# A change to a kernel

A Trainium2 kernel in raw Bass. Each change is traced through the code before it is run; then its result is given, and at the end why.

## The inputs

From the reference program:

~~~python
kernel_name = 'mk_gnn_preln_d1_gnn_r8_954763'
_drawn_inputs = setup_inputs
def setup_inputs(seed: int=0):
    np.random.seed(seed)
    _w = jnp.asarray
    def _rec_inputs():
        import jax
        import jax.numpy as jnp
        _gk = jax.random.key(seed)
        x = -0.000202 + 1 * jax.random.normal(jax.random.fold_in(_gk, 1), (12500, 128), jnp.float32)
        src = jax.random.randint(jax.random.fold_in(_gk, 2), (400000,), 0, 12500, jnp.int32)
        dst = jax.random.randint(jax.random.fold_in(_gk, 3), (400000,), 0, 12500, jnp.int32)
        _o = jnp.argsort(dst, stable=True)
        src = src[_o]
        dst = dst[_o]
        return (x, src, dst)
    x, src, dst = _rec_inputs()
    def _L0_gnn_setup():
        import jax, jax.numpy as jnp
        import numpy as np
        N_NODES = 6250
        N_EDGES = 100000
        DIM = 128
        BN_EPS = 1e-05
        key = jax.random.key(seed)
        ks = jax.random.split(key, 12)
        d = DIM
        s = 1.0 / np.sqrt(d)
        x = jax.random.normal(ks[0], (N_NODES, d), dtype=jnp.float32)
        edge_index = jax.random.randint(ks[1], (2, N_EDGES), 0, N_NODES, dtype=jnp.int64)
        W_msg = jax.random.uniform(ks[2], (d, d), jnp.float32, -s, s)
        b_msg = jax.random.uniform(ks[3], (d,), jnp.float32, -s, s)
        sa = 1.0 / np.sqrt(2 * d)
        W_att = jax.random.uniform(ks[4], (2 * d, 1), jnp.float32, -sa, sa)
        b_att = jax.random.uniform(ks[5], (1,), jnp.float32, -sa, sa)
        W_ih = jax.random.uniform(ks[6], (3 * d, d), jnp.float32, -s, s)
        b_ih = jax.random.uniform(ks[7], (3 * d,), jnp.float32, -s, s)
        W_hh = jax.random.uniform(ks[8], (3 * d, d), jnp.float32, -s, s)
        b_hh = jax.random.uniform(ks[9], (3 * d,), jnp.float32, -s, s)
        gamma = jnp.ones((d,), jnp.float32)
        beta = jnp.zeros((d,), jnp.float32)
        return {'x': x, 'edge_index': edge_index, 'W_msg': W_msg, 'b_msg': b_msg, 'W_att': W_att, 'b_att': b_att, 'W_ih': W_ih, 'b_ih': b_ih, 'W_hh': W_hh, 'b_hh': b_hh, 'gamma': gamma, 'beta': beta}
    _L0_gnn_all = _L0_gnn_setup()
    _L0_gnn_in = {k: v for k, v in _L0_gnn_all.items() if k in ('W_msg', 'b_msg', 'W_att', 'b_att', 'W_ih', 'b_ih', 'W_hh', 'b_hh', 'gamma', 'beta')}
    del _L0_gnn_all
    return {'x': x, 'src': src, 'dst': dst, 'L0_gnn_W_msg': _L0_gnn_in['W_msg'], 'L0_gnn_b_msg': _L0_gnn_in['b_msg'], 'L0_gnn_W_att': _L0_gnn_in['W_att'], 'L0_gnn_b_att': _L0_gnn_in['b_att'], 'L0_gnn_W_ih': _L0_gnn_in['W_ih'], 'L0_gnn_b_ih': _L0_gnn_in['b_ih'], 'L0_gnn_W_hh': _L0_gnn_in['W_hh'], 'L0_gnn_b_hh': _L0_gnn_in['b_hh'], 'L0_gnn_gamma': _L0_gnn_in['gamma'], 'L0_gnn_beta': _L0_gnn_in['beta']}
def setup_inputs(seed=0):
    import zlib
    import numpy as np
    out = dict(_drawn_inputs(seed))
    spreads = {'L0_gnn_gamma': (1.0, 0.2), 'L0_gnn_beta': (0.0, 0.1)}
    factors = {'L0_gnn_b_ih': 4.688, 'L0_gnn_b_hh': 4.889}
    for name, (base, spread) in spreads.items():
        noise = np.random.default_rng([zlib.crc32(name.encode()), seed]).standard_normal(out[name].shape)
        drawn = base * np.exp(spread * noise) if base else spread * noise
        out[name] = jnp.asarray(drawn.astype(out[name].dtype))
    for name, factor in factors.items():
        out[name] = (out[name] * factor).astype(out[name].dtype)
    return out
~~~

## The kernel

This version passes the check below. Parts that the changes do not touch are left out, as marked.

~~~python
from contextlib import ExitStack
import concourse.bass as bass
from concourse import mybir
F32 = mybir.dt.float32
I32 = mybir.dt.int32
U32 = mybir.dt.uint32
ALU = mybir.AluOpType
ACT = mybir.ActivationFunctionType
AX_X = mybir.AxisListType.X
ENGINE = mybir.EngineType
P = 128
SLOTS = 16
RING = 4
LAG = 2
CHUNK = 512
TPC = CHUNK // P
PER_TURN = 4
EPS = 1e-5
BOUNDED = "node ids and counts of blocks: 0 to the number of nodes by their definition"
def up(n, m):
    return -(-n // m) * m
def tiles_of(width):
    return [(j, min(P, width - j * P)) for j in range(-(-width // P))]
def earlier(turn, j, k):
    return (j - k, turn + 1) if j >= k else (j - k + SLOTS, turn)
def buffer_free(turn, j):
    if j + 1 >= RING:
        return turn * SLOTS + (j + 1 - RING)
    return 0 if isinstance(turn, int) else turn * SLOTS - (RING - 1 - j)
def uses(turn, b, ring):
    return turn * (PER_TURN // ring) + b // ring
def back(turn, b, k):
    return (turn, b - k) if b >= k else (turn - 1, b - k + PER_TURN)
def wait_reuse(engine, semaphore, times):
    if not (isinstance(times, int) and times == 0):
        engine.wait_ge(semaphore, times)
def gnn_program(nc, x, src, dst, W_msg, b_msg, W_att, b_att, W_ih, b_ih, W_hh, b_hh, gamma, beta, out):
    NODES, D = x.shape
    EDGES = src.shape[0]
    assert D == P and EDGES % P == 0
    TILES = EDGES // P
    ROWS = next(r for r in range(P, 0, -1) if TILES % r == 0)
    COLS = TILES // ROWS
    STEPS = up(TILES, SLOTS)
    TURNS = STEPS // SLOTS
    EXTRA = up((NODES - 1) // P, SLOTS)
    EXTRA_TURNS = EXTRA // SLOTS
    assert EXTRA <= P and 0 < TILES % SLOTS
    RAW = TURNS // 2
    WHOLE = TILES // SLOTS
    ROW = D + 1
    PAD = NODES + P
    CHUNKS = -(-NODES // CHUNK)
    LAST = NODES - (CHUNKS - 1) * CHUNK
    FULL_TURNS = (CHUNKS - 1) // PER_TURN
    assert PER_TURN * PER_TURN == SLOTS and TURNS % 2 == 0 and PER_TURN * (CHUNKS - 1) < RAW <= PER_TURN * CHUNKS
    assert (CHUNKS - 1) % PER_TURN == 0 and FULL_TURNS > 2
    assert COLS == CHUNKS
    BLOCKS = -(-NODES // P)
    LAST_BLOCK = NODES - (BLOCKS - 1) * P
    table = nc.dram_tensor("node_table", (NODES, ROW), F32, kind="Internal").ap()
    hT_dram = nc.dram_tensor("hT_spill", (P, NODES), F32, kind="Internal").ap()
    early_x_dram = nc.dram_tensor("early_x", (RAW * P, D), F32, kind="Internal").ap()
    early_rows_dram = nc.dram_tensor("early_rows", (RAW * P, ROW), F32, kind="Internal").ap()
    ex_starts_dram = nc.dram_tensor("extra_starts", (EXTRA, 1), I32, kind="Internal").ap()
    def early_of(c):
        return RAW - c * PER_TURN if isinstance(c, int) and c == CHUNKS - 1 else PER_TURN
    def width_of(c):
        return LAST if isinstance(c, int) and c == CHUNKS - 1 else CHUNK
    with ExitStack() as ctx:
        def sb(name, shape, dt=F32):
            return ctx.enter_context(nc.sbuf_tensor(name, shape, dt))
        def sem(name):
            return ctx.enter_context(nc.semaphore(name))
        def sems(name, n):
            return [sem(f"{name}{i}") for i in range(n)]
        ident = sb("ident", [P, P])
        ones = sb("ones", [P, P])
        before = sb("before", [P, P])
# ... lines 80 to 129 left out
        gate_ring = sb("gate_ring", [P, RING, P])
# ... lines 131 to 148 left out
        ps = ctx.enter_context(nc.psum_tensor("ps", [P, 8, 512], F32))
        def ps_rows(b, j):
            return ps[:, 2 + 2 * b + j // 2, (j % 2) * 256:(j % 2) * 256 + ROW]
        def ps_slot(j):
            return ps[:, j % RING, 0:P]
        R_SUM, Z_SUM, I_N, H_N = (slice(g * P, (g + 1) * P) for g in range(4))
# ... lines 155 to 188 left out
        idx_ready = sems("idx_ready", SLOTS // RING)
        gathered = sems("gathered", SLOTS)
        summed = sems("summed", SLOTS)
        gates_ready = sem("gates_ready")
        masks_ready = sem("masks_ready")
        steps_added = sem("steps_added")
# ... lines 195 to 224 left out
        ex_idx_first = sem("ex_idx_first")
        h_loaded = sem("h_loaded")
        block_free = sem("block_free")
        gru_summed = sem("gru_summed")
        r_done = sem("r_done")
        z_gate_done = sem("z_gate_done")
        gru_line = sem("gru_line")
        u_done = sem("u_done")
        n_done = sem("n_done")
        agg_complete = sem("agg_complete")
        x_back = sem("x_back")
        bn_line = sem("bn_line")
        bn_std = sem("bn_std")
        y_done = sems("y_done", 2)
        y_turned = sems("y_turned", 2)
        o_done = sems("o_done", 4)
        o_stored = sems("o_stored", 4)
        HALF = SLOTS // 2
        def window_starts(turn, j, engine):
            _, values = nc.values_load_multi_w_load_instructions(
                starts_all[0:1, bass.ds(turn * SLOTS + j, HALF)], engines=[engine],
                min_val=0, max_val=NODES, skip_runtime_bounds_check_because=BOUNDED)
            return list(values)
        def complete_blocks(turn, engine):
            _, (complete,) = nc.values_load_multi_w_load_instructions(
                complete_all[0:1, bass.ds(turn, 1)], engines=[engine], min_val=0, max_val=NODES,
                skip_runtime_bounds_check_because=BOUNDED)
            return complete
        def any_extra(eng, engine):
            _, (total,) = nc.values_load_multi_w_load_instructions(
                more_all[0:1, 0:1], engines=[engine], min_val=0, max_val=EXTRA,
                skip_runtime_bounds_check_because=BOUNDED)
            register = eng.alloc_register(f"extra_steps_{engine.name}")
            eng.reg_mov(register, total)
            return eng.If_ne(register, 0)
        block = ctx.enter_context(nc.Block())
        @block.sync
        def _(sp):
            def load_x(turn, b):
                c = PER_TURN * turn + b
                wait_reuse(sp, z_done[b], turn)
                if width_of(c) == CHUNK:
                    sp.dma_start(xbuf[:, b, :, :], x[bass.ds(c * CHUNK, CHUNK), :].rearrange("(t p) d -> p t d", p=P)
                                 ).then_inc(x_loaded[b], 16)
                else:
                    for j, n in tiles_of(LAST):
                        sp.dma_start(xbuf[0:n, b, j, :], x[c * CHUNK + j * P:c * CHUNK + j * P + n, :]
                                     ).then_inc(x_loaded[b], 16)
            def load_edges(turn, b):
                c = PER_TURN * turn + b
                done = uses(turn, b, 2) - 1
                for made in (src_made, dst_made):
                    wait_reuse(sp, made[b % 2], max(done, 0) if isinstance(turn, int) else done)
                for i, edges in enumerate((src, dst)):
                    sp.dma_start(edge_int[:, b, i, :], edges.rearrange("(p c e) -> p c e", c=COLS, e=P)[
                        :, bass.ds(c, 1), :].rearrange("p o e -> p (o e)")).then_inc(edges_loaded[b], 16)
            def store_h(turn, b):
                c = PER_TURN * turn + b
                sp.wait_ge(h_done[b % 2], uses(turn, b, 2) + 1)
                sp.dma_start(hT_dram[:, bass.ds(c * CHUNK, width_of(c))], hbuf[:, b % 2, 0:width_of(c)]
                             ).then_inc(h_stored[b % 2], 16)
            def store_early(turn, b):
                c = PER_TURN * turn + b
                n = early_of(c)
                sp.wait_ge(early_gathered[b], 16 * (PER_TURN * turn + n))
                sp.dma_start(early_x_dram[bass.ds(c * PER_TURN * P, n * P), :].rearrange("(t p) d -> p t d", p=P),
                             row_ring[:, b * PER_TURN:b * PER_TURN + n, 0:D]).then_inc(early_stored[b], 16)
            def store_rows(turn, b):
                c = PER_TURN * turn + b
                sp.wait_ge(rows_done[b % 2], uses(turn, b, 2) + 1)
                if width_of(c) == CHUNK:
                    sp.dma_start(table[bass.ds(c * CHUNK, CHUNK), :].rearrange("(t p) d -> p t d", p=P),
                                 rows_out[:, b % 2, :, :]).then_inc(table_stored[b % 2], 16)
                else:
                    for j, n in tiles_of(LAST):
                        sp.dma_start(table[c * CHUNK + j * P:c * CHUNK + j * P + n, :],
                                     rows_out[0:n, b % 2, j, :]).then_inc(table_stored[b % 2], 16)
# ... lines 302 to 315 left out
            sp.dma_start(ex_int[0:WHOLE - RAW, 0, :], src[0:WHOLE * SLOTS * P].rearrange("(t s e) -> t s e", s=SLOTS, e=P)[
                RAW:WHOLE, SLOTS - 1, :]).then_inc(early_src_loaded, 16)
            for b in range(3):
                if b:
# ... lines 320 to 360 left out
            def load_x_again(c, n):
                sp.dma_start(x_again[0:n, bass.ds(c, 1), :].rearrange("p o d -> p (o d)"),
                             x[bass.ds(c * P, n), :]).then_inc(x_back, 16)
# ... lines 364 to 373 left out
            def store_out(turn, b):
                c = PER_TURN * turn + b
                sp.wait_ge(o_done[b], turn + 1)
                if width_of(c) == CHUNK:
                    sp.dma_start(out[bass.ds(c * CHUNK, CHUNK), :].rearrange("(t p) d -> p t d", p=P),
                                 xbuf[:, b, :, :]).then_inc(o_stored[b], 16)
                else:
                    for j, n in tiles_of(LAST):
                        sp.dma_start(out[c * CHUNK + j * P:c * CHUNK + j * P + n, :], xbuf[0:n, b, j, :]
                                     ).then_inc(o_stored[b], 16)
# ... lines 384 to 391 left out
        def _(pool):
# ... lines 393 to 397 left out
            nc.gpsimd.iota(lane_p[:, :], [[0, 1]], base=0, channel_multiplier=1,
                           allow_small_or_imprecise_dtypes=True).then_inc(consts_made, 1)
            pool.wait_ge(consts_made, 5)
            nc.gpsimd.affine_select(out=ident[:, :], in_=ones[:, :], compare_op=ALU.is_equal, fill=0.0, base=0,
                                    pattern=[[1, P]], channel_multiplier=-1).then_inc(consts_made, 1)
            nc.gpsimd.affine_select(out=before[:, :], in_=ones[:, :], compare_op=ALU.is_gt, fill=0.0, base=0,
                                    pattern=[[1, P]], channel_multiplier=-1).then_inc(consts_made, 1)
            nc.gpsimd.memset(src_cols[:, TILES:], 0.0).then_inc(consts_made, 1)
            nc.gpsimd.memset(dst_cols[:, TILES:], -1.0).then_inc(consts_made, 1)
            nc.gpsimd.memset(starts_all[:, TILES:], NODES).then_inc(consts_made, 1)
            nc.gpsimd.memset(ex_f[0:RAW, 0, :], 0.0).then_inc(consts_made, 1)
            def gather_early(turn, b):
                c = PER_TURN * turn + b
                pool.wait_ge(early_idx_ready, c + 1)
                wait_reuse(pool, early_stored[b], 16 * turn)
                pool.sem_inc(waits_passed, 1)
                for i in range(b * PER_TURN, b * PER_TURN + early_of(c)):
                    nc.gpsimd.indirect_dma_start(
                        row_ring[:, i, 0:D], None, x,
                        bass.IndirectOffsetOnAxis(ap=idx_ring[:, i:i + 1], axis=0)).then_inc(early_gathered[b], 16)
            for b in range(PER_TURN):
                gather_early(0, b)
            with pool.Fori(1, FULL_TURNS) as turn:
                for b in range(PER_TURN):
                    gather_early(turn, b)
            gather_early(FULL_TURNS, 0)
            last_stores = 16 * (CHUNKS // 2 + len(tiles_of(LAST)))
            def gather(j):
                nc.gpsimd.indirect_dma_start(
                    row_ring[:, j, :], None, table,
                    bass.IndirectOffsetOnAxis(ap=idx_ring[:, j:j + 1], axis=0)).then_inc(gathered[j], 16)
            def steps(turn, slots):
                for j in range(slots):
                    pool.wait_ge(table_stored[0], last_stores)
                    pool.wait_ge(idx_ready[j // RING], turn)
                    pool.wait_ge(summed[j], turn)
                    gather(j)
            pool.wait_ge(table_stored[0], last_stores)
            pool.wait_ge(table_stored[1], 16 * (CHUNKS // 2))
            for b in range(PER_TURN):
                pool.wait_ge(early_stored[b], 16 * (FULL_TURNS + (b == 0)))
            for j in range(SLOTS):
                pool.wait_ge(idx_first, 1)
                gather(j)
            with pool.Fori(1, RAW) as turn:
                steps(turn, SLOTS)
            with pool.Fori(RAW, TURNS) as turn:
                steps(turn, SLOTS - 1)
            pool.wait_ge(more_totalled, 2)
            with any_extra(pool, ENGINE.Pool):
                pool.wait_ge(ex_idx_made, 1)
                for i, edges in enumerate((src, dst)):
                    nc.gpsimd.indirect_dma_start(
                        ex_int[0:EXTRA, i, :], None, edges.rearrange("(t e) -> t e", e=P),
                        bass.IndirectOffsetOnAxis(ap=ex_idx[0:EXTRA, :], axis=0)).then_inc(ex_gathered, 16)
                pool.wait_ge(ex_idx_first, 1)
                with pool.Fori(TURNS, TURNS + EXTRA_TURNS) as turn:
                    steps(turn, SLOTS)
        @block.scalar
        def _(act):
            def iteration(turn, b):
                c = PER_TURN * turn + b
                known = isinstance(turn, int)
                r = b % 2
                if not known or c < CHUNKS:
                    n = early_of(c)
                    wait_reuse(act, early_gathered[b], 16 * PER_TURN * turn)
                    nc.scalar.copy(idx_ring[:, b * PER_TURN:b * PER_TURN + n],
                                   early_cols[:, bass.ds(c * PER_TURN, n)]).then_inc(early_idx_ready, 1)
                if not known or 0 <= c - 2 < CHUNKS:
                    w = width_of(c - 2)
                    act.wait_ge(z_turned[r], uses(turn, b, 2))
                    if not known or c >= 4:
                        act.wait_ge(h_stored[r], 16 * (uses(turn, b, 2) - 1))
                        act.wait_ge(rows_summed[r], uses(turn, b, 2) - 1)
                    nc.scalar.activation(hbuf[:, r, 0:w], ps[:, r, 0:w], ACT.Relu).then_inc(h_done[r], 1)
                if not known or 0 <= c - 3 < CHUNKS:
                    d, w = c - 3, width_of(c - 3)
                    act.wait_ge(score_summed, d + 1)
                    nc.scalar.activation(dst_score[:, bass.ds(d * CHUNK, w)], ps[:, 6, 0:w], ACT.Identity,
                                         bias=b_att_all[:, 0:1]).then_inc(score_done, 1)
                if not known or 0 <= c - 2 < CHUNKS:
                    d = c - 2
                    act.wait_ge(edges_turned, d + 1)
                    for i, cols in enumerate((src_cols, dst_cols)):
                        last = nc.scalar.copy(cols[:, 0:TILES].rearrange("e (p c) -> e c p", c=COLS)[:, bass.ds(d, 1), :],
                                              ps[:, 7, i * P:i * P + ROWS].unsqueeze(1))
                    last.then_inc(edges_kept, 1)
                if not known or c < CHUNKS:
                    act.wait_ge(edges_loaded[b], 32 * (turn + 1))
                    wait_reuse(act, edges_turned, max(c - 1, 0) if known else c - 1)
                    nc.scalar.copy(edge_f[:, r, 0, :], edge_int[:, b, 0, :]).then_inc(src_made[r], 1)
                    n = len(tiles_of(width_of(c)))
# ... lines 491 to 515 left out
            for b in range(PER_TURN):
                act.wait_ge(early_gathered[b], 16 * (PER_TURN * FULL_TURNS + (early_of(CHUNKS - 1) if b == 0 else 0)))
            nc.scalar.copy(idx_ring[:, :], src_cols[:, 0:SLOTS]).then_inc(idx_first, 1)
            act.wait_ge(complete_made, 1)
            act.wait_ge(score_done, CHUNKS + 1)
            def gate(turn, j, start, landed, times):
                act.wait_ge(landed, 16 * times)
                if j % RING == RING - 1:
                    first = j + 1 - RING
                    nc.scalar.copy(idx_ring[:, first:j + 1], src_cols[:, bass.ds((turn + 1) * SLOTS + first, RING)]
                                   ).then_inc(idx_ready[j // RING], 1)
                wait_reuse(act, masks_ready, buffer_free(turn, j))
                nc.scalar.activation(gate_ring[:, j % RING, :], dst_score[:, bass.ds(start, P)], ACT.Sigmoid,
                                     bias=row_ring[:, j, D:ROW]).then_inc(gates_ready, 1)
            def gru_rz(c, w):
                act.wait_ge(gru_summed, c + 1)
                nc.scalar.activation(r_blk[:, 0:w], ps[:, 7, R_SUM][:, 0:w], ACT.Sigmoid, bias=b_rz[:, 0:1]
                                     ).then_inc(r_done, 1)
                nc.scalar.activation(z_blk[:, 0:w], ps[:, 7, Z_SUM][:, 0:w], ACT.Sigmoid, bias=b_rz[:, 1:2]
                                     ).then_inc(z_gate_done, 1)
            def gru_n(c, w):
                act.wait_ge(u_done, c + 1)
                nc.scalar.activation(n_blk[:, 0:w], t_blk[:, 0:w], ACT.Tanh, bias=b_gates[:, 2:3]).then_inc(n_done, 1)
# ... lines 539 to 541 left out
            def early_load(turn):
                wait_reuse(act, early_z_done, turn)
                act.dma_start(early_x[:, :], early_x_dram[bass.ds(turn * P, P), :]).then_inc(early_loaded, 16)
            def early_store(turn):
                act.wait_ge(early_rows_done, turn + 1)
                act.dma_start(early_rows_dram[bass.ds(turn * P, P), :], early_out[:, :]
                              ).then_inc(early_rows_stored, 16)
            def first_half(turn):
                starts = []
                complete = None if isinstance(turn, int) else complete_blocks(turn, ENGINE.Activation)
                for j in range(SLOTS):
                    if j % HALF == 0:
                        starts += window_starts(turn, j, ENGINE.Activation)
                    gate(turn, j, starts[j], gathered[j], turn + 1)
                    if j == 1 and not isinstance(turn, int):
                        early_store(turn - 1)
                    if j == 0:
                        early_load(turn)
                    if j == 8:
                        act.wait_ge(early_mv_done, turn + 1)
                        nc.scalar.activation(early_std[:, :], early_mv[:, 1:2], ACT.Sqrt, bias=eps[:, 0:1]
                                             ).then_inc(early_std_done, 1)
                    if j == 12:
                        act.wait_ge(early_turned, turn + 1)
                        nc.scalar.activation(early_h[:, :], ps[:, 4, 0:P], ACT.Relu).then_inc(early_h_done, 1)
                    if complete is not None:
                        gru_at(j, complete)
            def second_half(turn):
                starts = []
                complete = complete_blocks(turn, ENGINE.Activation)
                for j in range(SLOTS):
                    if j % HALF == 0:
                        starts += window_starts(turn, j, ENGINE.Activation)
                    if j < SLOTS - 1:
                        gate(turn, j, starts[j], gathered[j], turn + 1)
                    else:
                        gate(turn, j, starts[j], early_rows_loaded, turn - (RAW - 1))
                    if j == 3:
                        act.wait_ge(summed[SLOTS - 1], turn)
                        act.dma_start(row_ring[:, SLOTS - 1, :], early_rows_dram[bass.ds((turn - RAW) * P, P), :]
                                      ).then_inc(early_rows_loaded, 16)
                    gru_at(j, complete)
            def gru_at(j, complete):
                if j == SLOTS // 2 - 2:
                    with act.If_lt(blocks_through, complete):
                        gru_rz(act.snap(blocks_through, min_val=0, max_val=BLOCKS - 2), P)
                if j == SLOTS // 2 + 2:
                    with act.If_lt(blocks_through, complete):
                        gru_n(act.snap(blocks_through, min_val=0, max_val=BLOCKS - 2), P)
                        act.reg_add(blocks_through, blocks_through, 1)
            first_half(0)
            with act.Fori(1, RAW) as turn:
                first_half(turn)
            early_store(RAW - 1)
            act.wait_ge(early_rows_stored, 16 * RAW)
            with act.Fori(RAW, TURNS) as turn:
                second_half(turn)
            with any_extra(act, ENGINE.Activation):
                act.wait_ge(ex_kept, 1)
                nc.scalar.copy(idx_ring[:, :], src_cols[:, STEPS:STEPS + SLOTS]).then_inc(ex_idx_first, 1)
                act.wait_ge(ex_starts_loaded, 16)
                with act.Fori(TURNS, TURNS + EXTRA_TURNS) as turn:
                    starts = []
                for j in range(SLOTS):
                    if j % HALF == 0:
                        starts += window_starts(turn, j, ENGINE.Activation)
                        gate(turn, j, starts[j], gathered[j], turn + 1 if j < SLOTS - 1 else turn - (TURNS - RAW - 1))
            with act.Fori(act.snap(blocks_through, min_val=0, max_val=BLOCKS - 2), BLOCKS - 1) as c:
                gru_rz(c, P)
                gru_n(c, P)
            gru_rz(BLOCKS - 1, LAST_BLOCK)
            gru_n(BLOCKS - 1, LAST_BLOCK)
            act.wait_ge(bn_line, 1)
            nc.scalar.activation(bn[:, 0:1], bn_mv[:, 1:2], ACT.Sqrt, bias=eps[:, 0:1]).then_inc(bn_std, 1)
            act.wait_ge(bn_line, 5)
            def scale_step(turn, b):
                c, r = PER_TURN * turn + b, b % 2
                w = width_of(c)
                wait_reuse(act, y_turned[r], uses(turn, b, 2))
                nc.scalar.activation(hbuf[:, r, 0:w], agg[:, bass.ds(c * CHUNK, w)], ACT.Identity,
                                     bias=bn[:, 3:4], scale=bn[:, 2:3]).then_inc(y_done[r], 1)
            for b in range(PER_TURN):
                scale_step(0, b)
            with act.Fori(1, FULL_TURNS) as turn:
                for b in range(PER_TURN):
                    scale_step(turn, b)
            scale_step(FULL_TURNS, 0)
        @block.vector
        def _(dve):
            line = [0]
            def link(ins):
                line[0] += 1
                ins.then_inc(dve_line, 1)
                dve.wait_ge(dve_line, line[0])
            def iteration(turn, b):
                c = PER_TURN * turn + b
                known = isinstance(turn, int)
                if not known or c < CHUNKS:
                    tiles, r = tiles_of(width_of(c)), b % 2
                    dve.wait_ge(x_loaded[b], 16 * (turn + (1 if width_of(c) == CHUNK else len(tiles))))
                    for j, n in tiles:
                        last = nc.vector.bn_stats(stats[0:n, r, j, :], xbuf[0:n, b, j, :])
                    last.then_inc(stats_done[r], 1)
                    dve.wait_ge(stats_done[r], uses(turn, b, 2) + 1)
                    dve.sem_inc(waits_passed, 1)
                    for j, n in tiles:
                        last = nc.vector.bn_aggr(mv[0:n, r, j, :], stats[0:n, r, j, :])
                    last.then_inc(mv_done[r], 1)
                if not known or 0 <= c - 1 < CHUNKS:
# ... lines 651 to 656 left out
                    wait_reuse(dve, z_turned[r1], uses(t1, b1, 2))
                    dve.sem_inc(waits_passed, 1)
                    for j, n in tiles:
                        last = nc.vector.tensor_scalar(zbuf[0:n, r1, j, :], xbuf[0:n, b1, j, :],
# ... lines 661 to 663 left out
                if not known or c < CHUNKS:
                    dve.wait_ge(edges_loaded[b], 32 * (turn + 1))
                    wait_reuse(dve, edges_turned, max(c - 1, 0) if known else c - 1)
                    dve.sem_inc(waits_passed, 1)
                    nc.vector.tensor_scalar(edge_f[:, r, 1, :], edge_int[:, b, 1, :], edge_int[:, b, 1, 0:1], None,
                                            ALU.subtract).then_inc(dst_made[r], 1)
# ... lines 670 to 687 left out
            dve.wait_ge(early_src_loaded, 16)
            nc.vector.tensor_copy(ex_f[0:WHOLE - RAW, 0, :], ex_int[0:WHOLE - RAW, 0, :]).then_inc(early_src_made, 1)
            dve.wait_ge(early_src_turned, 1)
            nc.vector.tensor_copy(early_cols[:, :], ps[:, 5, 0:RAW]).then_inc(early_cols_made, 1)
            iteration(0, 0)
            iteration(0, 1)
# ... lines 694 to 725 left out
            def mask(turn, j):
                dve.wait_ge(gates_ready, turn * SLOTS + (j + 1))
                k, times = earlier(turn, j, RING)
                wait_reuse(dve, summed[k], times)
                nc.vector.scalar_tensor_tensor(
                    out=mask_ring[:, j % RING, :], in0=lane[:, :], scalar=dst_cols[:, bass.ds(turn * SLOTS + j, 1)],
                    in1=gate_ring[:, j % RING, :], op0=ALU.is_equal, op1=ALU.mult).then_inc(masks_ready, 1)
            def add(turn, j, start):
                dve.wait_ge(summed[j], turn + 1)
                wait_reuse(dve, steps_added, turn * SLOTS + j)
                window = agg[:, bass.ds(start, P)]
                nc.vector.tensor_tensor(window, ps_slot(j), window, ALU.add).then_inc(steps_added, 1)
            def gru_tu(c, w):
                dve.wait_ge(r_done, c + 1)
                dve.wait_ge(z_gate_done, c + 1)
                nc.vector.scalar_tensor_tensor(out=t_blk[:, 0:w], in0=ps[:, 7, H_N][:, 0:w], scalar=b_gates[:, 5:6],
                                               in1=r_blk[:, 0:w], op0=ALU.add, op1=ALU.mult).then_inc(gru_line, 1)
                dve.wait_ge(gru_line, 4 * c + 1)
                nc.vector.tensor_tensor(t_blk[:, 0:w], ps[:, 7, I_N][:, 0:w], t_blk[:, 0:w], ALU.add
                                        ).then_inc(u_done, 1)
            def gru_new(c, w):
                dve.wait_ge(n_done, c + 1)
                dve.wait_ge(h_loaded, 16 * (c + 1))
                new = agg[:, bass.ds(c * P, w)]
                nc.vector.tensor_tensor(t_blk[:, 0:w], h_blk[:, 0:w], n_blk[:, 0:w], ALU.subtract).then_inc(gru_line, 1)
                dve.wait_ge(gru_line, 4 * c + 2)
                nc.vector.tensor_tensor(t_blk[:, 0:w], z_blk[:, 0:w], t_blk[:, 0:w], ALU.mult).then_inc(gru_line, 1)
                dve.wait_ge(gru_line, 4 * c + 3)
                nc.vector.tensor_tensor(new, n_blk[:, 0:w], t_blk[:, 0:w], ALU.add).then_inc(gru_line, 1)
                dve.wait_ge(gru_line, 4 * c + 4)
                nc.vector.bn_stats(bn_all[:, bass.ds(c, 1), :].rearrange("p o s -> p (o s)"), new
                                   ).then_inc(block_free, 1)
# ... lines 758 to 762 left out
            def first_half(turn):
                starts = []
                complete = None if isinstance(turn, int) else complete_blocks(turn, ENGINE.DVE)
                for j in range(SLOTS):
                    if j % HALF == 0:
                        starts += window_starts(turn, j, ENGINE.DVE)
                    mask(turn, j)
                    if j >= LAG:
                        add(turn, j - LAG, starts[j - LAG])
                    if j == 4:
                        dve.wait_ge(early_loaded, 16 * (turn + 1))
                        nc.vector.bn_stats(early_stats[:, :], early_x[:, :]).then_inc(early_stats_done, 1)
                        dve.wait_ge(early_stats_done, turn + 1)
                        dve.sem_inc(waits_passed, 1)
                        nc.vector.bn_aggr(early_mv[:, :], early_stats[:, :]).then_inc(early_mv_done, 1)
                    if j == 9:
                        dve.wait_ge(early_std_done, turn + 1)
                        nc.vector.reciprocal(early_rstd[:, :], early_std[:, :]).then_inc(early_rstd_done, 1)
                        dve.wait_ge(early_rstd_done, turn + 1)
                        wait_reuse(dve, early_turned, turn)
                        dve.sem_inc(waits_passed, 1)
                        nc.vector.tensor_scalar(early_z[:, :], early_x[:, :], early_mv[:, 0:1], early_rstd[:, 0:1],
                                                ALU.subtract, ALU.mult).then_inc(early_z_done, 1)
                    if j == 15:
                        dve.wait_ge(early_summed, turn + 1)
                        wait_reuse(dve, early_rows_stored, 16 * turn)
                        nc.vector.tensor_tensor(early_out[:, :], ps[:, 5, 0:ROW], b_table[:, :], ALU.add
                                                ).then_inc(early_rows_done, 1)
                    if complete is not None:
                        gru_at(j, complete)
                for j in range(SLOTS - LAG, SLOTS):
                    add(turn, j, starts[j])
            def second_half(turn):
                starts = []
                complete = complete_blocks(turn, ENGINE.DVE)
                for j in range(SLOTS):
                    if j % HALF == 0:
                        starts += window_starts(turn, j, ENGINE.DVE)
                    mask(turn, j)
                    if j >= LAG:
                        add(turn, j - LAG, starts[j - LAG])
                    gru_at(j, complete)
                for j in range(SLOTS - LAG, SLOTS):
                    add(turn, j, starts[j])
            def gru_at(j, complete):
                if j == SLOTS // 2:
                    with dve.If_lt(blocks_through, complete):
                        gru_tu(dve.snap(blocks_through, min_val=0, max_val=BLOCKS - 2), P)
                if j == SLOTS // 2 + 4:
                    with dve.If_lt(blocks_through, complete):
                        gru_new(dve.snap(blocks_through, min_val=0, max_val=BLOCKS - 2), P)
                        dve.reg_add(blocks_through, blocks_through, 1)
            first_half(0)
            with dve.Fori(1, RAW) as turn:
                first_half(turn)
            with dve.Fori(RAW, TURNS) as turn:
                second_half(turn)
            with any_extra(dve, ENGINE.DVE):
                nc.vector.tensor_tensor_scan(more_sum[:, :], ones[0:ROWS, 0:COLS], more_f[:, :], 0.0, ALU.mult, ALU.add
                                             ).then_inc(prefix_made, 1)
                dve.wait_ge(prefix_summed, 1)
                link(nc.vector.tensor_copy(row_before[:, :], ps[0:ROWS, 7, 0:1]))
                link(nc.vector.tensor_scalar(more_sum[:, :], more_sum[:, :], row_before[:, 0:1], None, ALU.add))
                link(nc.vector.memset(count[:, :, :], 0.0))
                for c in range(COLS):
                    link(nc.vector.tensor_scalar(at_or_below[:, :], lane[0:ROWS, 0:EXTRA], more_sum[:, c:c + 1], None,
                                                 ALU.is_ge))
                    nc.vector.tensor_tensor(count[:, 0, :], count[:, 0, :], at_or_below[:, :], ALU.add)
                    link(nc.vector.scalar_tensor_tensor(
                        out=count[:, 1, :], in0=at_or_below[:, :], scalar=more_f[:, c:c + 1], in1=count[:, 1, :],
                        op0=ALU.mult, op1=ALU.add))
                nc.vector.tensor_copy(row_before[:, :], count[:, 0, 0:1]).then_inc(ex_counted, 1)
                dve.wait_ge(ex_counts_summed, 1)
                tile_k, done_k = ps[0:EXTRA, 7, 8:9], ps[0:EXTRA, 7, 16:17]
                e = ex[0:EXTRA, :]
                nc.vector.tensor_scalar(ex_idx[0:EXTRA, :], tile_k, float(TILES - 1), None, ALU.min
                                        ).then_inc(ex_idx_made, 1)
                nc.vector.tensor_scalar(e[:, 0:1], tile_k, float(TILES), None, ALU.is_ge)
                link(nc.vector.tensor_tensor(e[:, 1:2], lane_p[0:EXTRA, :], done_k, ALU.subtract))
                link(nc.vector.tensor_scalar(e[:, 1:2], e[:, 1:2], 1.0, float(P), ALU.add, ALU.mult))
# ... lines 843 to 848 left out
                link(nc.vector.tensor_copy(ex_start[0:EXTRA, :], e[:, 5:6]))
                nc.vector.tensor_scalar(ex_f[0:EXTRA, 1, :], ex_f[0:EXTRA, 1, :], e[:, 5:6], None, ALU.subtract
                                        ).then_inc(ex_made, 1)
                dve.wait_ge(ex_turned, 1)
                nc.vector.tensor_copy(src_cols[:, STEPS:STEPS + EXTRA], ps[:, 6, 0:EXTRA])
                nc.vector.tensor_copy(dst_cols[:, STEPS:STEPS + EXTRA], ps[:, 6, P:P + EXTRA]).then_inc(ex_kept, 1)
                dve.wait_ge(ex_starts_loaded, 16)
                dve.wait_ge(ex_kept, 1)
                with dve.Fori(TURNS, TURNS + EXTRA_TURNS) as turn:
                    starts = []
                for j in range(SLOTS):
# ... lines 860 to 879 left out
            def out_step(turn, b):
                c, r = PER_TURN * turn + b, b % 2
                dve.wait_ge(y_turned[r], uses(turn, b, 2) + 1)
                wait_reuse(dve, o_stored[b], 16 * turn)
                if width_of(c) == CHUNK:
                    last = nc.vector.tensor_tensor(xbuf[:, b, :, :], ps[:, r, :].rearrange("p (t d) -> p t d", d=D),
                                                   x_again[:, bass.ds(c * TPC, TPC), :], ALU.add)
                else:
                    for j, n in tiles_of(LAST):
                        last = nc.vector.tensor_tensor(xbuf[0:n, b, j, :], ps[0:n, r, j * P:(j + 1) * P],
                                                       x_again[0:n, c * TPC + j, :], ALU.add)
                last.then_inc(o_done[b], 1)
# ... lines 892 to 899 left out
        def _(pe):
# ... lines 901 to 933 left out
            pe.wait_ge(early_src_made, 1)
            nc.tensor.transpose(ps[:, 5, 0:RAW], ex_f[0:RAW, 0, :], ident[0:RAW, 0:RAW]).then_inc(early_src_turned, 1)
            iteration(0, 0)
            iteration(0, 1)
# ... lines 938 to 960 left out
            pe.wait_ge(complete_made, 1)
            def scatter(turn, j):
                pe.wait_ge(masks_ready, turn * SLOTS + (j + 1))
                wait_reuse(pe, steps_added, buffer_free(turn, j))
                nc.tensor.matmul(ps_slot(j), row_ring[:, j, 0:D], mask_ring[:, j % RING, :],
                                 start=True, stop=True).then_inc(summed[j], 1)
            def gru(c, w):
                pe.wait_ge(h_loaded, 16 * (c + 1))
                pe.wait_ge(block_free, c + 1)
                a, h = agg[:, bass.ds(c * P, w)], h_blk[:, 0:w]
                for g, part in enumerate((R_SUM, Z_SUM)):
                    nc.tensor.matmul(ps[:, 7, part][:, 0:w], gates[:, 3 + g, :], h, start=True, stop=False)
                    nc.tensor.matmul(ps[:, 7, part][:, 0:w], gates[:, g, :], a, start=False, stop=True)
                nc.tensor.matmul(ps[:, 7, H_N][:, 0:w], gates[:, 5, :], h, start=True, stop=True)
                nc.tensor.matmul(ps[:, 7, I_N][:, 0:w], gates[:, 2, :], a, start=True, stop=True
                                 ).then_inc(gru_summed, 1)
            blocks_through = pe.alloc_register("pe_blocks_through")
            pe.reg_mov(blocks_through, 0)
            def gru_in_turn(turn, complete):
                with pe.If_lt(blocks_through, complete):
                    pe.wait_ge(steps_added, turn * SLOTS)
                    gru(pe.snap(blocks_through, min_val=0, max_val=BLOCKS - 2), P)
                    pe.reg_add(blocks_through, blocks_through, 1)
            def first_half(turn):
                complete = None if isinstance(turn, int) else complete_blocks(turn, ENGINE.PE)
                for j in range(SLOTS):
                    scatter(turn, j)
                    if j == 1 and complete is not None:
                        gru_in_turn(turn, complete)
                    if j == 10:
                        pe.wait_ge(early_z_done, turn + 1)
                        wait_reuse(pe, early_h_done, turn)
                        nc.tensor.transpose(ps[:, 4, 0:P], early_z[:, :], ident[:, :]).then_inc(early_turned, 1)
                    if j == 13:
                        pe.wait_ge(early_h_done, turn + 1)
                        wait_reuse(pe, early_rows_done, turn)
                        nc.tensor.matmul(ps[:, 5, 0:ROW], early_h[:, :], w_table[:, :], start=True, stop=True
                                         ).then_inc(early_summed, 1)
            first_half(0)
            with pe.Fori(1, RAW) as turn:
                first_half(turn)
            with pe.Fori(RAW, TURNS) as turn:
                complete = complete_blocks(turn, ENGINE.PE)
                for j in range(SLOTS):
                    scatter(turn, j)
                    if j == 1:
                        gru_in_turn(turn, complete)
            with any_extra(pe, ENGINE.PE):
                pe.wait_ge(prefix_made, 1)
                nc.tensor.matmul(ps[0:ROWS, 7, 0:1], before[0:ROWS, 0:ROWS], more_sum[:, COLS - 1:COLS],
                                 start=True, stop=True).then_inc(prefix_summed, 1)
                pe.wait_ge(ex_counted, 1)
                nc.tensor.matmul(ps[0:EXTRA, 7, 8:9], count[:, 0, :], ones[0:ROWS, 0:1], start=True, stop=True)
                nc.tensor.matmul(ps[0:EXTRA, 7, 16:17], count[:, 1, :], ones[0:ROWS, 0:1], start=True, stop=True
                                 ).then_inc(ex_counts_summed, 1)
                pe.wait_ge(ex_made, 1)
                for i in range(2):
                    last = nc.tensor.transpose(ps[:, 6, i * P:i * P + EXTRA], ex_f[0:EXTRA, i, :],
                                               ident[0:EXTRA, 0:EXTRA])
                last.then_inc(ex_turned, 1)
                with pe.Fori(TURNS, TURNS + EXTRA_TURNS) as turn:
                    for j in range(SLOTS):
                        scatter(turn, j)
            pe.wait_ge(agg_complete, 1)
            with pe.Fori(pe.snap(blocks_through, min_val=0, max_val=BLOCKS - 2), BLOCKS - 1) as c:
                gru(c, P)
            gru(BLOCKS - 1, LAST_BLOCK)
            def back_step(turn, b):
                c, r = PER_TURN * turn + b, b % 2
                pe.wait_ge(y_done[r], uses(turn, b, 2) + 1)
                if not isinstance(turn, int) or c >= 2:
                    t2, b2 = back(turn, b, 2)
                    pe.wait_ge(o_done[b2], t2 + 1)
                for j, n in tiles_of(width_of(c)):
                    last = nc.tensor.transpose(ps[0:n, r, j * P:(j + 1) * P], hbuf[:, r, j * P:j * P + n], ident[:, :])
                last.then_inc(y_turned[r], 1)
            for b in range(PER_TURN):
                back_step(0, b)
            with pe.Fori(1, FULL_TURNS) as turn:
                for b in range(PER_TURN):
                    back_step(turn, b)
            back_step(FULL_TURNS, 0)
_INS = ['x', 'src', 'dst', 'L0_gnn_W_msg', 'L0_gnn_b_msg', 'L0_gnn_W_att', 'L0_gnn_b_att', 'L0_gnn_W_ih',
        'L0_gnn_b_ih', 'L0_gnn_W_hh', 'L0_gnn_b_hh', 'L0_gnn_gamma', 'L0_gnn_beta']
def kernel(**inputs):
# ... lines 1046 to 1051 left out
    for name in _INS:
        a = _np.ascontiguousarray(inputs[name])
        arrays[f"in_{name}_dram"] = a
        args.append(nc.dram_tensor(f"in_{name}_dram", a.shape, _mybir.dt.from_np(a.dtype), kind="ExternalInput").ap())
    shape = inputs['x'].shape
    args.append(nc.dram_tensor("out_0_dram", shape, _mybir.dt.float32, kind="ExternalOutput").ap())
# ... lines 1058 to 1061 left out
~~~

## The check

Each version is built for the chip and then run in the instruction-level simulator with its race detector on. The run must end, and the outputs must be finite and agree with the reference within bounds. A version can fail by a data race, a semaphore race, a deadlock, NaN or inf, wrong values, a read of memory that it has not written, or a refusal by the build. The simulator fills memory that was never written with NaN and refuses most reads of bytes that still belong to an earlier tile.

## Change 1, to the kernel above

~~~diff
--- before.py
+++ after.py
@@ -43,6 +43,7 @@
     COLS = TILES // ROWS
     STEPS = up(TILES, SLOTS)
     TURNS = STEPS // SLOTS
+    PADDED = STEPS - TILES
     EXTRA = up((NODES - 1) // P, SLOTS)
     EXTRA_TURNS = EXTRA // SLOTS
     assert EXTRA <= P and 0 < TILES % SLOTS
@@ -240,6 +241,9 @@
         o_done = sems("o_done", 4)
         o_stored = sems("o_stored", 4)
         HALF = SLOTS // 2
+        def count_padded(engine, *counters):
+            for counter in counters:
+                engine.sem_inc(counter, PADDED)
         def window_starts(turn, j, engine):
             _, values = nc.values_load_multi_w_load_instructions(
                 starts_all[0:1, bass.ds(turn * SLOTS + j, HALF)], engines=[engine],
@@ -441,8 +445,9 @@
                 gather(j)
             with pool.Fori(1, RAW) as turn:
                 steps(turn, SLOTS)
-            with pool.Fori(RAW, TURNS) as turn:
+            with pool.Fori(RAW, TURNS - 1) as turn:
                 steps(turn, SLOTS - 1)
+            steps(TURNS - 1, SLOTS - PADDED)
             pool.wait_ge(more_totalled, 2)
             with any_extra(pool, ENGINE.Pool):
                 pool.wait_ge(ex_idx_made, 1)
@@ -566,21 +571,22 @@
                         nc.scalar.activation(early_h[:, :], ps[:, 4, 0:P], ACT.Relu).then_inc(early_h_done, 1)
                     if complete is not None:
                         gru_at(j, complete)
-            def second_half(turn):
+            def second_half(turn, slots):
                 starts = []
-                complete = complete_blocks(turn, ENGINE.Activation)
-                for j in range(SLOTS):
+                complete = None if isinstance(turn, int) else complete_blocks(turn, ENGINE.Activation)
+                for j in range(slots):
                     if j % HALF == 0:
                         starts += window_starts(turn, j, ENGINE.Activation)
                     if j < SLOTS - 1:
                         gate(turn, j, starts[j], gathered[j], turn + 1)
                     else:
                         gate(turn, j, starts[j], early_rows_loaded, turn - (RAW - 1))
-                    if j == 3:
+                    if j == 3 and slots == SLOTS:
                         act.wait_ge(summed[SLOTS - 1], turn)
                         act.dma_start(row_ring[:, SLOTS - 1, :], early_rows_dram[bass.ds((turn - RAW) * P, P), :]
                                       ).then_inc(early_rows_loaded, 16)
-                    gru_at(j, complete)
+                    if complete is not None:
+                        gru_at(j, complete)
             def gru_at(j, complete):
                 if j == SLOTS // 2 - 2:
                     with act.If_lt(blocks_through, complete):
@@ -594,9 +600,13 @@
                 first_half(turn)
             early_store(RAW - 1)
             act.wait_ge(early_rows_stored, 16 * RAW)
-            with act.Fori(RAW, TURNS) as turn:
-                second_half(turn)
+            with act.Fori(RAW, TURNS - 1) as turn:
+                second_half(turn, SLOTS)
+            second_half(TURNS - 1, SLOTS - PADDED)
             with any_extra(act, ENGINE.Activation):
+                count_padded(act, gates_ready)
+                for q in range((SLOTS - PADDED) // RING, SLOTS // RING):
+                    act.sem_inc(idx_ready[q], 1)
                 act.wait_ge(ex_kept, 1)
                 nc.scalar.copy(idx_ring[:, :], src_cols[:, STEPS:STEPS + SLOTS]).then_inc(ex_idx_first, 1)
                 act.wait_ge(ex_starts_loaded, 16)
@@ -605,7 +615,8 @@
                 for j in range(SLOTS):
                     if j % HALF == 0:
                         starts += window_starts(turn, j, ENGINE.Activation)
-                        gate(turn, j, starts[j], gathered[j], turn + 1 if j < SLOTS - 1 else turn - (TURNS - RAW - 1))
+                        times = turn + 1 if j < SLOTS - PADDED else turn if j < SLOTS - 1 else turn - (TURNS - RAW - 1)
+                        gate(turn, j, starts[j], gathered[j], times)
             with act.Fori(act.snap(blocks_through, min_val=0, max_val=BLOCKS - 2), BLOCKS - 1) as c:
                 gru_rz(c, P)
                 gru_n(c, P)
@@ -792,17 +803,18 @@
                         gru_at(j, complete)
                 for j in range(SLOTS - LAG, SLOTS):
                     add(turn, j, starts[j])
-            def second_half(turn):
+            def second_half(turn, slots):
                 starts = []
-                complete = complete_blocks(turn, ENGINE.DVE)
-                for j in range(SLOTS):
+                complete = None if isinstance(turn, int) else complete_blocks(turn, ENGINE.DVE)
+                for j in range(slots):
                     if j % HALF == 0:
                         starts += window_starts(turn, j, ENGINE.DVE)
                     mask(turn, j)
                     if j >= LAG:
                         add(turn, j - LAG, starts[j - LAG])
-                    gru_at(j, complete)
-                for j in range(SLOTS - LAG, SLOTS):
+                    if complete is not None:
+                        gru_at(j, complete)
+                for j in range(slots - LAG, slots):
                     add(turn, j, starts[j])
             def gru_at(j, complete):
                 if j == SLOTS // 2:
@@ -815,9 +827,11 @@
             first_half(0)
             with dve.Fori(1, RAW) as turn:
                 first_half(turn)
-            with dve.Fori(RAW, TURNS) as turn:
-                second_half(turn)
+            with dve.Fori(RAW, TURNS - 1) as turn:
+                second_half(turn, SLOTS)
+            second_half(TURNS - 1, SLOTS - PADDED)
             with any_extra(dve, ENGINE.DVE):
+                count_padded(dve, masks_ready, steps_added)
                 nc.vector.tensor_tensor_scan(more_sum[:, :], ones[0:ROWS, 0:COLS], more_f[:, :], 0.0, ALU.mult, ALU.add
                                              ).then_inc(prefix_made, 1)
                 dve.wait_ge(prefix_summed, 1)
@@ -999,13 +1013,17 @@
             first_half(0)
             with pe.Fori(1, RAW) as turn:
                 first_half(turn)
-            with pe.Fori(RAW, TURNS) as turn:
+            with pe.Fori(RAW, TURNS - 1) as turn:
                 complete = complete_blocks(turn, ENGINE.PE)
                 for j in range(SLOTS):
                     scatter(turn, j)
                     if j == 1:
                         gru_in_turn(turn, complete)
+            for j in range(SLOTS - PADDED):
+                scatter(TURNS - 1, j)
             with any_extra(pe, ENGINE.PE):
+                for j in range(SLOTS - PADDED, SLOTS):
+                    pe.sem_inc(summed[j], 1)
                 pe.wait_ge(prefix_made, 1)
                 nc.tensor.matmul(ps[0:ROWS, 7, 0:1], before[0:ROWS, 0:ROWS], more_sum[:, COLS - 1:COLS],
                                  start=True, stop=True).then_inc(prefix_summed, 1)
~~~

### Trace

1. The diff, hunk by hunk:
- `PADDED = STEPS - TILES`, a new constant.
- `count_padded`: `sem_inc` of listed semaphores by PADDED.
- Pool: loop RAW..TURNS-2, then `steps(TURNS - 1, SLOTS - PADDED)`; touches `row_ring`, `gathered`, `idx_ready`, `summed`.
- Activation `second_half(turn, slots)`: fewer slots, no `gru_at` for a Python turn, early row load only at full size.
- Activation: last turn peeled; in the extra branch, increments of `gates_ready` and `idx_ready`.
- Activation extra gates: new `times`.
- Vector `second_half`: same form; last turn peeled; extra branch increments `masks_ready`, `steps_added`.
- PE: last turn peeled, no GRU block in it; extra branch increments `summed[j]`.

2. Numbers. NODES 12500 and EDGES 400000 give TILES 3125, ROWS 125, COLS 25, STEPS 3136, TURNS 196, RAW 98, WHOLE 195. PADDED is 11 and SLOTS - PADDED is 5. EXTRA is 112. The peeled turn is 195, with steps 3120 to 3124, which are exactly the last real tiles. No real edge is lost.

3. Pool. The loop's last trip is turn 194, slots 0 to 14. Then j = 0..4 at turn 195 wait `idx_ready[j // RING]` >= 195 and `summed[j]` >= 195. Activation increments `idx_ready[0]` once per turn at j = 3 and `idx_ready[1]` at j = 7, so turns 0..194 give 195. PE gives `summed[j]` 195 after turn 194. Both waits are met, and each gather reads indices copied in turn 194.

4. Early rows. Turns 98..194 load row blocks 0..96, used at j = 15 with count `turn - 97`, 1 to 97. Slot 15 of turn 195 is step 3135, padding. The load dropped there fed only padding, so nothing real misses it.

5. Vector, turn 195. Is the helper's integer form sound here? `earlier(195, 0, 4)` gives (12, 195), so `mask` waits `summed[12]` >= 195, the scatter of step 3116, which is the previous reader of `mask_ring` slot 0. For j = 4 it gives (0, 196), the scatter of step 3120. Adds 0, 1, 2 run at j = 2, 3, 4 and `range(3, 5)` runs adds 3 and 4, each waiting `steps_added` >= 3120 + j. All five windows are added, in order.

6. `buffer_free` also takes the turn. Its last line is `return 0 if isinstance(turn, int) else turn * SLOTS - (RING - 1 - j)`. With turn 195 as a Python integer, j = 0, 1, 2 return 0, and `wait_reuse` emits nothing for integer 0. In the earlier loop form the same slots waited for 3117, 3118 and 3119. j = 3 returns 3120 and j = 4 returns 3121, as before. Two callers lose three waits each: `scatter` on PE (`steps_added`) and `gate` on Activation (`masks_ready`).

7. PE. Could scatter(195, 0) overwrite `ps_slot(0)` while Vector's add of step 3116 reads it? The scatter waits `masks_ready` >= 3121, that is mask(195, 0). Before issuing that mask, Vector passed add(194, 15), whose wait is `steps_added` >= 194*16 + 15 = 3119. Thus adds 3116, 3117 and 3118 had completed. Those are the previous readers of slots 0, 1 and 2. This suspicion closes through the Vector wait followed by the mask's increment.

8. Activation. gate(195, 0) writes `gate_ring[:, 0, :]`. Its previous reader is mask(194, 12), step 3116, through `in1=gate_ring[:, j % RING, :]`, whose completion makes `masks_ready` 3117. What orders them now? Activation's latest wait on `masks_ready` is in gate(194, 15): `buffer_free` = 3104 + 12 = 3116. That covers step 3115 and not 3116.

9. Does the other wait of gate(195, 0) help? It waits `gathered[0]` >= 16*196. Pool's gather waits `summed[0]` >= 195, the scatter of step 3104, which implies only masks up to 3105, and `idx_ready[0]` >= 195, from Activation's own j = 3. Pool's preceding gather, (194, 14), needs `summed[14]` >= 194 and, from Activation, `idx_ready[3]` >= 194. None reaches 3117.

10. Of the other Activation waits of turn 194, `summed[15]` >= 194 at j = 3 concerns step 3103. The slot-15 row wait is for a DMA. `gru_rz` at j = 6 waits `gru_summed`, produced by PE after its j = 1, and `gru_n` at j = 10 waits `u_done`, produced by Vector at its j = 8; both are conditional. `window_starts(195, 0)` reads `starts_all` and waits for no mask. Nothing closes the gap.

11. Slots 1 and 2 are the same: gate(195, 1) against mask 3117, gate(195, 2) against mask 3118. The wait for 3120 at j = 3 comes after those three writes. The engines are separate streams; the Trainium skill's architecture page says that they synchronise only through semaphores. Vector also runs behind, since mask(194, 12) waits the scatter of step 3112 and follows the adds, while slot 0's gather of turn 195 could land much earlier. The overlap is reachable in timing as well as unordered.

12. GRU work. All three engines skip `gru_at`/`gru_in_turn` at turn 195 together. The register-bounded tail loops run the remaining blocks, so block counts agree.

13. Extra branch. Counters are filled: `gates_ready`, `masks_ready` and `steps_added` by 11, `summed[5..15]` by 1, and `idx_ready[1..3]` by 1 since 5 // 4 = 1. Gathers of turn 196: j < 5 gives 197, j = 5..14 gives 196, j = 15 gives 99. These match the issue counts. Whether the branch runs depends on the data.

14. Left-out Vector lines after the extra branch may wait on a step total. Without the branch `steps_added` ends at 3125. Those lines are unseen and come after turn 195.

15. Weighing: the certain fault is the missing `masks_ready` ordering on `gate_ring` slots 0 to 2 at turn 195, met before the extra branch and before the tail. The overwritten gates could also give wrong values, but the race detector should report the unordered Activation write against the Vector read first. A data race is forecast.

Verdict before the run: it fails with a data race (chance of passing: 4 in 100).

### Result

The version failed with a data race.

~~~text
RaceCondition: Single-core race (core 0)
WRITE(gate_ring) without proper synchronization with prior op READ(gate_ring) which is DVE instruction #7707, but this WRITE is only synchronized with DVE instructions through #7705.
Prior Instruction I-3541 : DVE TensorScalarPtr out=[dt.float32@mask_ring_set:[[512, 128], [1, 128]]] in=[dt.float32@lane_set:[[128, 128], [1, 128]], dt.float32@dst_cols_set:R[DVE_tmp_3544][[3248, 128], [1, 1]], dt.float32@gate_ring_set:[[512, 128], [1, 128]]] op0=AluOpType.is_equal reverse0=False op1=AluOpType.mult reverse1=False apply_transpose=False is_tensor_scalar_addr=False is_scalar_tensor_tensor=True is_tensor_tensor_scan=False negate_second_output=False  update:S[masks_ready]++1
Current Instruction I-2071 : ACT Activation out=[dt.float32@gate_ring_set:[[512, 128], [1, 128]]] in=[dt.float32@region_set:R[Activation_tmp_2069][[12800, 128], [1, 128]], dt.float32@row_ring_set+128:[[2064, 128], [1, 1]], 1, 0] func=ActivationFunctionType.Sigmoid  update:S[gates_ready]++1
~~~

## Trying a fix

Step 8 found this: the write is `gate(195, 0)`, #7707 is the mask of step 3116, and #7705 is that of step 3115. `buffer_free` must return 0 only for turn 0; mending it there also restores the waits of slots 1 and 2 and of `scatter`.

~~~diff
--- before.py
+++ after.py
@@ -27,5 +27,5 @@
     if j + 1 >= RING:
         return turn * SLOTS + (j + 1 - RING)
-    return 0 if isinstance(turn, int) else turn * SLOTS - (RING - 1 - j)
+    return 0 if isinstance(turn, int) and turn == 0 else turn * SLOTS - (RING - 1 - j)
 def uses(turn, b, ring):
     return turn * (PER_TURN // ring) + b // ring
~~~

Slots 0, 1 and 2 of turn 195 wait again for 3117, 3118 and 3119 on `masks_ready` and `steps_added`. Turn 194 supplies all three counts, so these waits cannot deadlock, and turn 0 still emits none. The remaining risk is a left-out Vector wait after the extra branch: if it asks for 3136 adds, `steps_added` stops at 3125 when the branch is skipped. A pass is likelier than that. Chance of passing: 72 in 100.

The patched version passed the check.

The pass confirms that waits for 3117, 3118 and 3119 at turn 195 clear the reported race and cause no deadlock, for these inputs in the simulator; the patched version was not run on a chip. It cures the fault and keeps every part of the change. On `scatter` it adds more order than needed, since step 7 covers those slots. The pass does not show whether the extra branch ran.

## Why change 1 failed

The deciding rule is in the code: an integer `turn` stands for turn 0 in the last line of `buffer_free`, and `wait_reuse` emits nothing for integer 0. Before the change `turn` was a loop register there, so these slots kept their waits. The Trainium skill's architecture page says that engines run in parallel and synchronise only through semaphores. On a chip a gate could therefore be overwritten before its mask reads it; not run.

The trace in hindsight. The trace's forecast was right, and by the real cause. Step 6 found the integer shortcut; steps 8 to 10 decided it, and they hold. The result settles the Activation suspicion of step 8. It does not test step 7: the patched version restores the PE waits too, and that closure stands on 194*16 + 15 = 3119 in the code. Step 14, and the doubt about a wait for 3136 adds before the last run, rested on left-out lines. The pass shows only that no such wait blocked this run; since it does not show whether the extra branch was skipped, the doubt about a skipped branch stays open. Step 11's claim about timing was a guess, which the race does not need.

To carry over. When a loop's last trip is peeled and its index becomes a Python integer, check each helper that tests `isinstance(turn, int)` for a meaning of "first turn", and recount the reuse wait of every buffer it guards.
